# A change to a kernel

A Trainium2 kernel in raw Bass for eight cores. Each change is traced through the code before it is run; then its result is given, and at the end why.

## The inputs

From the reference program:

~~~python
kernel_name = 'mk_prb_d1_jaxref_2048_1bb340'
def setup_inputs(seed: int = 0):
    np.random.seed(seed)
    _w = jnp.asarray
    def _L0_attn_setup():
        import jax, jax.numpy as jnp
        import numpy as np
        D_MODEL = 2048
        B, L = (4, 2048)
        def _dwconv(x, w, b):
            y = jax.lax.conv_general_dilated(x, w, window_strides=(1,), padding=[(2, 0)], feature_group_count=x.shape[1], dimension_numbers=('NCH', 'OIH', 'NCH'))
            return y + b[None, :, None]
        key = jax.random.key(seed)
        ks = jax.random.split(key, 12)
        D = D_MODEL
        s = 0.02
        inp = {'u': jax.random.normal(ks[0], (B, L, D), jnp.float32), 'Wq': jax.random.normal(ks[1], (D, D), jnp.float32) * s, 'bq': jnp.zeros((D,), jnp.float32), 'Wk': jax.random.normal(ks[2], (D, D), jnp.float32) * s, 'bk': jnp.zeros((D,), jnp.float32), 'Wv': jax.random.normal(ks[3], (D, D), jnp.float32) * s, 'bv': jnp.zeros((D,), jnp.float32), 'convq_w': jax.random.normal(ks[4], (D, 1, 3), jnp.float32) * 0.5, 'convq_b': jnp.zeros((D,), jnp.float32), 'convk_w': jax.random.normal(ks[5], (D, 1, 3), jnp.float32) * 0.5, 'convk_b': jnp.zeros((D,), jnp.float32), 'ssm_kernel': jax.random.normal(ks[6], (D, L), jnp.float32) * 0.01, 'D_skip': jax.random.normal(ks[7], (D,), jnp.float32), 'Wo': jax.random.normal(ks[8], (D, D), jnp.float32) * s, 'bo': jnp.zeros((D,), jnp.float32)}
        return inp
    _L0_attn_in = _L0_attn_setup()
    def _L0_ffn_setup():
        import jax, jax.numpy as jnp
        import numpy as np
        D_MODEL = 2048
        D_FF = 8192
        BATCH = 4
        SEQ = 2048
        MAX_EXP = 4
        NUM_BITS = 8
        C_CHUNKS = 2
        SCALE = 0.1
        def _pow2_ternary(key, out_dim, in_dim, max_exp):
            k1, k2 = jax.random.split(key)
            t = jax.random.randint(k1, (out_dim, in_dim), -1, 2).astype(jnp.float32)
            e = jax.random.randint(k2, (out_dim, in_dim), 0, max_exp + 1).astype(jnp.float32)
            return t * jnp.exp2(-e)
        def _lookup_act(h):
            total_bits = NUM_BITS * C_CHUNKS
            qmax = 2 ** (total_bits - 1) - 1
            qmin = -2 ** (total_bits - 1)
            q = jnp.clip(jnp.round(h / SCALE), qmin, qmax)
            return jax.nn.gelu(q * SCALE)
        key = jax.random.key(seed)
        kx, k1, k2 = jax.random.split(key, 3)
        x = jax.random.normal(kx, (BATCH, SEQ, D_MODEL), dtype=jnp.float32)
        W1 = _pow2_ternary(k1, D_FF, D_MODEL, MAX_EXP)
        W2 = _pow2_ternary(k2, D_MODEL, D_FF, MAX_EXP)
        return {'x': x, 'W1': W1, 'W2': W2}
    _L0_ffn_in = _L0_ffn_setup()
    _d = {
        "L0_attn_u": _L0_attn_in["u"],
        "L0_attn_Wq": _L0_attn_in["Wq"],
        "L0_attn_bq": _L0_attn_in["bq"],
        "L0_attn_Wk": _L0_attn_in["Wk"],
        "L0_attn_bk": _L0_attn_in["bk"],
        "L0_attn_Wv": _L0_attn_in["Wv"],
        "L0_attn_bv": _L0_attn_in["bv"],
        "L0_attn_convq_w": _L0_attn_in["convq_w"],
        "L0_attn_convq_b": _L0_attn_in["convq_b"],
        "L0_attn_convk_w": _L0_attn_in["convk_w"],
        "L0_attn_convk_b": _L0_attn_in["convk_b"],
        "L0_attn_ssm_kernel": _L0_attn_in["ssm_kernel"],
        "L0_attn_D_skip": _L0_attn_in["D_skip"],
        "L0_attn_Wo": _L0_attn_in["Wo"],
        "L0_attn_bo": _L0_attn_in["bo"],
        "L0_ffn_W1": _L0_ffn_in["W1"],
        "L0_ffn_W2": _L0_ffn_in["W2"],
    }
    _x0 = _d["L0_attn_u"]
    _d["L0_attn_u"] = jax.random.normal(jax.random.fold_in(jax.random.key(seed), 1), (2, 4096, 2048), dtype=_x0.dtype)
    del _x0
    return _d
~~~

## The kernel

This version passes the check below. Parts that the changes do not touch are left out, as marked.

~~~python
import numpy as np
from contextlib import ExitStack
import concourse.bass as bass
import concourse.mybir as mybir
from concourse.bass_utils import run_bass_kernel_spmd
F32 = mybir.dt.float32
BF16 = mybir.dt.bfloat16
I16 = mybir.dt.int16
AF = mybir.ActivationFunctionType
OP = mybir.AluOpType
NCORES = 8
B, L, D, DFF, KLEN = 2, 4096, 2048, 8192, 2048
CPB = NCORES // B
NOWN = L // CPB
NT = 25
HIST = KLEN + 1
EC = D // 128
FC = DFF // 128
BL = 512
NB = (NOWN + KLEN) // BL
NW = NB - 1
GR = 4
GS = D // GR
MAGIC = 12582912.0
ROWS_B = 32
SEGS = [(0, 342, 0), (342, 684, 0), (684, 1025, 0), (1025, 1537, 1),
        (1537, 2049, 1), (2049, 2561, 2), (2561, 3073, 2)]
V_BQ, V_BK, V_BV, V_CQ, V_CK, V_CQB, V_CKB, V_VALID, V_ZMASK = (
    0, 16, 32, 48, 96, 144, 160, 176, 180)
NVEC = 184
HU = 1024
def make_tables():
    n = np.arange(256, dtype=np.float64)[:, None] + 0.5
    k = np.arange(256, dtype=np.float64)[None, :]
    dc = np.cos(np.pi * (2 * k + 1) / 512 * n)
    ds = -np.sin(np.pi * (2 * k + 1) / 512 * n)
    nh, kh = n[:128], k[:, :128]
    soc = np.cos(np.pi * (2 * kh + 1) / 256 * nh)
    sos = -np.sin(np.pi * (2 * kh + 1) / 256 * nh)
    sec = np.cos(np.pi * kh / 128 * nh)
# ... lines 41 to 43 left out
    for t in (dc, ds):
        for kt in range(2):
            for o in range(2):
                tiles.append(t[kt * 128:(kt + 1) * 128, o * 128:(o + 1) * 128])
    tiles += [soc, sos, sec, ses]
    for t in (dc, ds):
        for o in range(2):
            tiles.append(t[255:127:-1, o * 128:(o + 1) * 128])
    fwd = np.concatenate(tiles, axis=1).astype(np.float32)
    p = 512 + np.arange(512, dtype=np.float64)[None, :]
    kk = np.arange(128, dtype=np.float64)[:, None]
    inv = []
    for th in (2 * np.pi * (2 * kk + 1) / 1024, 2 * np.pi * (2 * (kk + 128) + 1) / 1024,
               2 * np.pi * (4 * kk + 2) / 1024, 2 * np.pi * kk / 256):
        inv.append(2.0 / 1024 * np.cos(th * (p + 1)))
        inv.append(-2.0 / 1024 * np.sin(th * (p + 1)))
    inv[6][0, :] = 1.0 / 1024
    inv[7][0, :] = (1.0 / 1024) * (-1.0) ** p[0]
    return fwd, np.concatenate(inv, axis=1).astype(np.float32)
T_DC, T_DS, T_SOC, T_SOS, T_SEC, T_SES, T_DCR, T_DSR = 0, 4, 8, 9, 10, 11, 12, 14
def row_layout(w):
    r = w.shape[0] // 128
    return np.ascontiguousarray(
        w.reshape(r, 128, 2, 8, 128).transpose(0, 2, 4, 3, 1).reshape(r, 2, 128, HU))
# ... lines 68 to 80 left out
    def cols(v):
        return v.reshape(16, 128).T
    cq, ck = f["L0_attn_convq_w"][:, 0, :], f["L0_attn_convk_w"][:, 0, :]
    vecs = np.concatenate(
        [cols(f["L0_attn_bq"]), cols(f["L0_attn_bk"]), cols(f["L0_attn_bv"])]
        + [cols(cq[:, j]) for j in range(3)] + [cols(ck[:, j]) for j in range(3)]
        + [cols(f["L0_attn_convq_b"]), cols(f["L0_attn_convk_b"])], axis=1)
# ... lines 88 to 106 left out
        src = max(t0 - HIST, 0)
# ... lines 108 to 121 left out
def build_nc():
    nc = bass.Bass("TRN2", target_bir_lowering=False)
    def din(name, shape):
        return nc.dram_tensor(name, list(shape), F32, kind="ExternalInput").ap()
    x_slab = din("x_slab", (NT * 128, D))
# ... lines 127 to 136 left out
    out = nc.dram_tensor("out", [NOWN, D], F32, kind="ExternalOutput").ap()
    kvw_sp = nc.dram_tensor("kvw_sp", [D, 2 * NW * BL], BF16, kind="Internal").ap()
    khat_sp = nc.dram_tensor("khat_sp", [GR, 9, 128, 4, GS], BF16, kind="Internal").ap()
    kvt_sp = nc.dram_tensor("kvt_sp", [5, 128, 10 * GS], BF16, kind="Internal").ap()
    a_sp = nc.dram_tensor("a_sp", [ROWS_B, 128, NOWN], BF16, kind="Internal").ap()
    with ExitStack() as S:
        def sem(name):
            return S.enter_context(nc.semaphore(name))
        def alloc(stack, name, cols, dt=BF16, **kw):
            return stack.enter_context(nc.sbuf_tensor("sb_" + name, [128, cols], dt, **kw))
        psum = S.enter_context(nc.psum_tensor("ps", [128, 4096], F32))
        def bank(i):
            return psum[:, 512 * i:512 * (i + 1)]
        vecs = alloc(S, "vecs", NVEC, F32)
# ... lines 151 to 157 left out
        SK = ExitStack()
# ... lines 159 to 162 left out
        KR = 5
        kst = [kvw[2][:, (4 + i) * GS:(5 + i) * GS] for i in range(KR)]
        dskb = kvw[2][0:1, 9 * GS:10 * GS]
        SA = ExitStack()
        high = alloc(SA, "high", 8 * 2050)
        hist3 = [t.rearrange("p (h t) -> p h t", h=8) for t in (low, high)]
        ring_a = ring + [ub[i].bitcast(BF16) for i in range(2)] + [
            alloc(SA, f"ringa{i}", HU) for i in range(2)]
        kp = [alloc(SA, f"kp{i}", 3076) for i in range(2)]
        vv = [alloc(SA, f"vv{i}", 3072) for i in range(2)]
        ident = alloc(SA, "ident", 128)
        bkg = alloc(SA, "bkg", 48, F32)
        bvg = alloc(SA, "bvg", 48, F32)
        st6 = [alloc(SA, f"st6{i}", 24, F32) for i in range(2)]
        NM = 4
        mvs = [alloc(SA, f"mvs{i}", 4, F32) for i in range(NM)]
        SL = ExitStack()
        xt = [alloc(SL, f"xt{i}", D, F32)[:, :] for i in range(3)]
        xt += [kvw[i].bitcast(F32)[:, 0:D] for i in range(2)]
        NX = len(xt)
        xnb = [alloc(SL, f"xnb{i}", D) for i in range(2)]
# ... lines 184 to 190 left out
        SB = ExitStack()
# ... lines 192 to 204 left out
        def prod_part(g, m, c):
            if c == 0 and g % 2 == 1:
                return pr1[:, 2 * m * GS:2 * (m + 1) * GS]
            return pr[:, (8 * m + 2 * c) * GS:(8 * m + 2 * c + 2) * GS]
# ... lines 209 to 222 left out
        for ec in range(16):
            units += [(d_wk[ec, 0], 4 * ec % 8), (d_wk[ec, 1], (4 * ec + 1) % 8),
                      (d_wv[ec, 0], (4 * ec + 2) % 8), (d_wv[ec, 1], (4 * ec + 3) % 8)]
        UB = len(units)
# ... lines 227 to 231 left out
        UD = len(units)
# ... lines 233 to 235 left out
        nload, before, seen = [], [], {}
        for i, (_, slot) in enumerate(units):
            phys = slot if slot < 4 else (slot if i < UB else slot + 4)
            nload.append(seen.get(phys, (0, None))[0] + 1)
            before.append(seen.get(phys, (0, None))[1])
            seen[phys] = (nload[i], i)
        def unit_tile(i):
            slot = units[i][1]
            return ring_a[slot] if i < UB else ring_d[slot]
        s_w = [sem(f"s_w{i}") for i in range(12)]
        def unit_sem(i):
            slot = units[i][1]
            return s_w[slot if slot < 4 else (slot if i < UB else slot + 4)]
        s_wu, s_wd = sem("s_wu"), sem("s_wd")
        s_vec, s_tab, s_idt, s_invt = sem("s_vec"), sem("s_tab"), sem("s_idt"), sem("s_invt")
        s_x = [sem(f"s_x{i}") for i in range(NX)]
        s_ln, s_rcp, s_rstd, s_nrm = sem("s_ln"), sem("s_rcp"), sem("s_rstd"), sem("s_nrm")
        s_tp, s_eva, s_evd = sem("s_tp"), sem("s_eva"), sem("s_evd")
        s_bias = sem("s_bias")
        s_kvmm, s_kvev = sem("s_kvmm"), sem("s_kvev")
        s_pad, s_dv, s_conv, s_kv, s_win = (
            sem("s_pad"), sem("s_dv"), sem("s_conv"), sem("s_kv"), sem("s_win"))
        s_kvst = sem("s_kvst")
        s_raw = sem("s_raw")
# ... lines 260 to 264 left out
        s_xmm, s_xev, s_kh, s_kh3 = sem("s_xmm"), sem("s_xev"), [sem("s_kh0"), sem("s_kh1")], sem("s_kh3")
        s_ta, s_tb, s_tc, s_td, s_p = sem("s_ta"), sem("s_tb"), sem("s_tc"), sem("s_td"), sem("s_p")
        s_imm, s_y2 = sem("s_imm"), sem("s_y2")
        s_qmm, s_qev, s_qa, s_q = sem("s_qmm"), sem("s_qev"), sem("s_qa"), sem("s_q")
        s_bq = sem("s_bq")
        s_fmm, s_fq, s_fz, s_gelu = sem("s_fmm"), sem("s_fq"), sem("s_fz"), sem("s_gelu")
        s_ast = [sem("s_ast0"), sem("s_ast1")]
        s_ald = sem("s_ald")
        s_bo = sem("s_bo")
        s_xr = [sem(f"s_xr{i}") for i in range(8)]
        s_dmm, s_xb, s_ob = sem("s_dmm"), sem("s_xb"), sem("s_ob")
        s_ost = [sem(f"s_ost{i}") for i in range(8)]
        tiles_of_seg = [3, 6, 8, 12, 16, 20, 24]
        pend = [(ec, kv, sg) for sg in range(7) for ec in range(2) for kv in range(2)]
        after_tile = []
        for k in range(NT):
            got = []
            while pend and len(got) < 2 and tiles_of_seg[pend[0][2]] <= k - 1:
                got.append(pend.pop(0))
            after_tile.append(got)
        after_tile[-1] += pend
        start_jobs = [j for got in after_tile for j in got]
        main_jobs = [(ec, kv, sg) for ec in range(2, 16) for kv in range(2) for sg in range(7)]
        akv = start_jobs + main_jobs
        aidx = {j: n for n, j in enumerate(akv)}
        kv_need = [1 + max(n for j, n in aidx.items() if j[0] == ec) for ec in range(16)]
        kjobs = [(g, j) for g in range(GR) for j in range(4)]
        NK = 8 * len(kjobs)
        kev_of = (1, 2, 3, 4, 5, 6, 8, 10)
        kev_entry = (1, 2, 3, 4, 5, 6, 7, 9, 10)
        entry_row = (0, 1, 2, 3, 4, 5, 6, 8, 7)
        ab_count = [n + sum(j == 0 for _, j in kjobs[:n]) for n in range(17)]
        def kst_free(E, e):
            if e >= KR:
                E.wait_ge(s_kst[e % KR], 16 * (e // KR))
        def seg_cols(sg, kv):
            s, e, _ = SEGS[sg]
            return (max(s, 1) if kv else s), e
        def unit_free(i):
            if i % 2 == 0:
                return s_wu, i // 2 + 1
            if i < UB:
                return s_kvmm, aidx[(i // 4, i // 2 % 2, 6)] + 1
            if i < UD:
                kind, r = jobs[(i - UB) // 2]
                return (s_qmm, 3 * r + 3) if kind == "Q" else (s_fmm, ftile[(r, 1)] + 1)
            p, q = (i - UD) // 40, (i - UD) % 40 // 2
            return (s_dmm, 8 * p + 8) if q == 19 else (s_wd, 19 * p + q + 1)
        def put_tokens(copy, half, k):
            src = bank(4 + 2 * (k % 2) + half).bitcast(BF16).rearrange("p (h t) -> p h t", h=8)
            h0, h1 = 8 * half, 8 * half + 8
            if k == 0:
                return copy(hist3[half][:, :, 0:1], src[:, :, 127:128])
            if k <= 16:
                last = copy(hist3[half][:, :, 128 * k - 127:128 * k + 1], src)
                if k == 16:
                    last = copy(own3[:, h0:h1, 0:2], src[:, :, 126:128])
                return last
            o = 2 + 128 * (k - 17)
            return copy(own3[:, h0:h1, o:o + 128], src)
        def seg_tokens(sg, kv, h):
            s, e = seg_cols(sg, kv)
            if s >= HIST:
                return own3[:, h, s - 2047:e - 2047]
            return hist3[h // 8][:, h % 8, s:e]
        arrive = [(n, (n - 3) % 3, "ahead") for n in range(3, 8)]
        arrive += [(n, n, "transpose") for n in range(3)]
# ... lines 332 to 340 left out
        frows = [r for kind, r in jobs if kind == "F"]
        ftile = {(r, tj): 2 * n + tj for n, r in enumerate(frows) for tj in range(2)}
        jt = [(kind, r, x) for kind, r in jobs for x in range(3 if kind == "Q" else 2)]
        jt_of = {t: n for n, t in enumerate(jt)}
        QSPAN = [(0, 342), (342, 684), (684, 1026)]
        def row_bank(t):
            return bank(jt_of[t] % 3)
        def inv_step(s):
            if s >= 4 and s % 4 < 2:
                return s // 4 - 1, s % 4
            return None
        def step_tiles(s):
            tiles = [("F", 2 * s, 0), ("F", 2 * s, 1), ("F", 2 * s + 1, 0), ("F", 2 * s + 1, 1)]
            nx = [3, 3, 2, 3] if s == 0 else [0, 0, 0, 3]
            if s + 1 < 16:
                tiles += [("Q", s + 1, x) for x in range(3)]
                nx += [2, 2, 3]
            return list(zip(tiles, nx if s + 2 < 16 else [0] * 7))
        blk = S.enter_context(nc.Block())
        @blk.gpsimd
        def _(E):
            E.dma_start(out=ident[:, :], in_=d_ident[:, :]).then_inc(s_idt, 16)
            def unit(i):
                if before[i] is not None:
                    E.wait_ge(*unit_free(before[i]))
                if i == UD + 4:
                    E.wait_ge(s_fmm, 2 * FC)
                E.dma_start(out=unit_tile(i)[:, :], in_=units[i][0]).then_inc(unit_sem(i), 16)
            def ssm_load(n):
                g, j = kjobs[n]
                if n >= 1:
                    E.wait_ge(s_fold, n)
                E.dma_start(out=raw, in_=d_ssm[g, j]).then_inc(s_raw, 16)
                if j == 0:
                    E.dma_start(out=dskb, in_=d_dskip[g]).then_inc(s_dsk, 16)
            for i in range(8):
                unit(i)
            E.wait_ge(s_nrm, 16)
            E.dma_start(out=fwdk[:, :], in_=d_fwd[:, :]).then_inc(s_tab, 16)
            ssm_load(0)
            nk = 1
            for pair in range(4, 32):
                if nk < 16 and 7 * (pair - 7) > 8 * (nk - 2) + 3:
                    ssm_load(nk)
                    nk += 1
                unit(2 * pair)
                unit(2 * pair + 1)
            for i in range(UB, len(units)):
                if i == UB + 12:
                    E.wait_ge(s_win, 16)
                    E.dma_start(out=invt[:, :], in_=d_inv[:, :]).then_inc(s_invt, 16)
                unit(i)
        @blk.sync
        def _(E):
            def x_tile(k):
                if k >= NX:
                    E.wait_ge(s_nrm, k - NX + 1)
                E.dma_start(out=xt[k % NX], in_=x_slab[k * 128:(k + 1) * 128, :]
                            ).then_inc(s_x[k % NX], 16)
            x_tile(0)
            E.dma_start(out=vecs[:, :], in_=d_vecs[:, :]).then_inc(s_vec, 16)
            for k in range(1, NT):
                x_tile(k)
            def kv_store(ec):
                E.wait_ge(s_win, ec + 1)
                E.dma_start(out=kvw_sp[ec * 128:(ec + 1) * 128, :], in_=wout[:, :]
                            ).then_inc(s_kvst, 16)
            def khat_store(m):
                n, r = m // 8, m % 8
                g, j = kjobs[n]
                for x in {6: (6,), 7: (7, 8)}.get(r, (r,)):
                    e = 9 * n + x
                    E.wait_ge(s_kev, 10 * n + kev_entry[x])
                    E.dma_start(out=khat_sp[g, entry_row[x], :, 3 - j, :], in_=kst[e % KR]
                                ).then_inc(s_kst[e % KR], 16)
            def transposed(n, home):
                g, i = n // 4, n % 4
                E.wait_ge(s_kvst, 16 * min(4 * (g + 1), 16))
                for w in range(NW):
                    for t in range(2):
# ... lines 421 to 433 left out
            def ahead(n):
                if n < 6:
                    E.wait_ge(s_kmm, NK)
                    E.wait_ge(s_kev, 160)
                    for x in range(KR):
                        E.wait_ge(s_kst[x], 16 * len(range(x, 144, KR)))
                else:
                    E.wait_ge(s_kvt[n - 6], 16)
                transposed(n, (n - 3) % 3)
            def put_by(n):
                E.wait_ge(s_kvw[(n - 3) % 3], ahead_at[n])
                E.dma_start(out=kvt_sp[n - 3], in_=kvw[(n - 3) % 3][:, :]).then_inc(s_kvt[n - 3], 16)
            def first(n):
                E.wait_ge(s_kvt[(3, 4, 2)[n]], 16)
                transposed(n, n)
            def later(n):
                done = n - 3
                step = 4 * (done // 4) + (1, 1, 2, 3)[done % 4]
                E.wait_ge(s_xmm, 10 * (step + 1))
                if n < 8:
                    E.wait_ge(s_kvt[n - 3], 16)
                    E.dma_start(out=kvw[n % 3][:, :], in_=kvt_sp[n - 3]).then_inc(s_kvw[n % 3], 16)
                else:
                    transposed(n, n % 3)
            for idx in range(len(main_jobs)):
                if idx < NK:
                    khat_store(idx)
# ... lines 461 to 474 left out
                    ahead(6)
                    put_by(5)
                elif (ec, t) == (13, 12):
                    ahead(7)
                    put_by(6)
                elif (ec, t) == (14, 4):
                    put_by(7)
                    first(0)
                elif (ec, t) == (14, 12):
                    first(1)
                elif (ec, t) == (15, 4):
                    first(2)
            E.wait_ge(s_kvmm, 14 * 16)
            for s in range(2):
                E.dma_start(out=kh[s].rearrange("p (r d) -> p r d", r=2),
                            in_=khat_sp[0, 2 * s:2 * s + 2].rearrange("r p j d -> p r (j d)")
                            ).then_inc(s_kh[s], 16)
            kv_store(15)
            for n in range(3, 16):
                later(n)
            E.wait_ge(s_y2, 32)
            E.wait_ge(s_imm, 32)
            E.wait_ge(s_gelu, 2 * ROWS_B)
            for i in range(2):
                E.wait_ge(s_ast[i], 16 * ROWS_B // 2)
# ... lines 500 to 504 left out
            for p in range(4):
                for tc in range(8):
                    if p >= 1:
                        E.wait_ge(s_ost[tc], 16 * p)
                    r0 = 127 + HIST + tc * 128
                    E.dma_start(out=xo[tc], in_=x_slab[r0:r0 + 128, p * 512:(p + 1) * 512]
                                ).then_inc(s_xr[tc], 16)
                for tc in range(8):
                    E.wait_ge(s_ob, 8 * p + tc + 1)
                    E.dma_start(out=out[tc * 128:(tc + 1) * 128, p * 512:(p + 1) * 512],
                                in_=xo[tc]).then_inc(s_ost[tc], 16)
            for tc in range(8):
                E.wait_ge(s_ost[tc], 16 * 4)
        @blk.tensor
        def _(E):
            def transposes(k):
                E.wait_ge(s_nrm, k + 1)
                for h in range(2):
                    if k >= 2:
                        E.wait_ge(s_eva if h == 0 else s_evd, k - 1)
                    dst = bank(4 + 2 * (k % 2) + h).bitcast(BF16)
                    for i in range(8):
                        c = (8 * h + i) * 128
                        tr = E.transpose(dst[:, i * 128:(i + 1) * 128],
                                         xnb[k % 2][:, c:c + 128], ident[:, :])
                    tr.then_inc(s_tp, 1)
            def kv_job(job):
                ec, kv, sg = job
                n = aidx[job]
                u = 4 * ec + 2 * kv
                s, e = seg_cols(sg, kv)
                if n >= 4:
                    E.wait_ge(s_kvev, n - 3)
                for h in range(16):
                    if h % 8 == 0:
                        E.wait_ge(unit_sem(u + h // 8), 16 * nload[u + h // 8])
                    mm = E.matmul(bank(n % 4)[:, :e - s],
                                  unit_tile(u + h // 8)[:, (h % 8) * 128:(h % 8 + 1) * 128],
                                  seg_tokens(sg, kv, h), start=(h == 0), stop=(h == 15))
                    if sg == 6 and h == 7:
                        mm.then_inc(s_wu, 1)
                mm.then_inc(s_kvmm, 1)
            def table(i):
                return fwdk[:, i * 128:(i + 1) * 128]
            def ssm_result(m):
                n, r = m // 8, m % 8
                if r == 0:
                    E.wait_ge(s_fold, n + 1)
                fo = fold[n % 2]
                a, b, c, d, sec, sos, soc, ses = (fo[:, q * GS:(q + 1) * GS] for q in range(8))
                terms = [[(T_DC, c), (T_DCR, d)], [(T_DS, a), (T_DSR, b)],
                         [(T_DC + 1, c), (T_DCR + 1, d)], [(T_DS + 1, a), (T_DSR + 1, b)],
                         [(T_SOC, soc)], [(T_SOS, sos)], [(T_SEC, sec)], [(T_SES, ses)]][r]
                if m >= 4:
                    E.wait_ge(s_kev, 10 * ((m - 4) // 8) + kev_of[(m - 4) % 8])
                for x, (t, src) in enumerate(terms):
                    mm = E.matmul(bank(4 + m % 4), table(t), src,
                                  start=(x == 0), stop=(x == len(terms) - 1))
                mm.then_inc(s_kmm, 1)
            E.wait_ge(s_idt, 16)
            for k in range(NT):
                transposes(k)
                for job in after_tile[k]:
                    need = tiles_of_seg[job[2]] + 1
                    E.wait_ge(s_eva, need)
                    E.wait_ge(s_evd, need)
                    kv_job(job)
            E.wait_ge(s_eva, NT)
            E.wait_ge(s_evd, NT)
            E.wait_ge(s_tab, 16)
            for idx, job in enumerate(main_jobs):
                kv_job(job)
                if idx < NK:
                    ssm_result(idx)
            def row_tile(t):
# ... lines 580 to 590 left out
                for h in range(16):
                    if h % 8 == 0 and x == 0:
                        E.wait_ge(unit_sem(u + h // 8), 16 * nload[u + h // 8])
                    mm = E.matmul(row_bank(t)[:, :e - s],
                                  unit_tile(u + h // 8)[:, (h % 8) * 128:(h % 8 + 1) * 128],
                                  own3[:, h, s:e], start=(h == 0), stop=(h == 15))
                    if last and h == 7:
                        mm.then_inc(s_wu, 1)
                mm.then_inc(s_qmm if kind == "Q" else s_fmm, 1)
            def forward(m):
                s, r, w = m // 10, m % 10 // NW, m % NW
                g, c = s // 4, s % 4
                if w == 0:
                    n = 4 * g + (r if c < 2 else c)
                    E.wait_ge(s_kvw[n % 3], landed[n])
                if m >= 3:
                    E.wait_ge(s_xev, m - 2)
                if c < 2:
                    src = kvw[(4 * g + r) % 3]
                    base = T_DC if r == 0 else T_DS
                    terms = [(base + 2 * t + c, src[:, (2 * w + t) * GS:(2 * w + t + 1) * GS])
                             for t in range(2)]
                else:
                    src = kvw[(4 * g + c) % 3]
                    base = T_SOC if c == 2 else T_SEC
                    terms = [(base + r, src[:, (2 * w + r) * GS:(2 * w + r + 1) * GS])]
                for x, (t, rhs) in enumerate(terms):
                    mm = E.matmul(bank(3 + m % 3), table(t), rhs,
                                  start=(x == 0), stop=(x == len(terms) - 1))
                mm.then_inc(s_xmm, 1)
            def inverse(g, m, h):
                n = 8 * g + 4 * m + h
                if n == 0:
                    E.wait_ge(s_invt, 16)
                if h == 0:
                    E.wait_ge(s_p, 2 * (4 * g + 3) + m + 1)
                if n >= 2:
                    E.wait_ge(s_y2, n - 1)
                for i in range(8):
                    part = prod_part(g, m, i // 2)
                    o = i % 2 * GS + h * 128
                    mm = E.matmul(bank(6 + n % 2), part[:, o:o + 128],
                                  invt[:, i * 512:(i + 1) * 512],
                                  start=(i == 0), stop=(i == 7))
                mm.then_inc(s_imm, 1)
            E.wait_ge(s_kvev, 14 * 16)
            E.wait_ge(s_kev, 160)
            for i in range(3):
                forward(i)
            m = 3
            for x in range(3):
                row_tile(("Q", 0, x))
                for _ in range(3):
                    forward(m)
                    m += 1
            for s in range(16):
                for i, (t, nx) in enumerate(step_tiles(s)):
                    row_tile(t)
                    if inv_step(s) and i < 4:
                        inverse(*inv_step(s), i)
                    for _ in range(nx):
                        forward(m)
                        m += 1
            for i, (kind, r) in enumerate(cjobs):
                for x in range(2):
                    row_tile((kind, r, x))
# ... lines 657 to 660 left out
            for p in range(4):
                for q in range(20):
                    us = [UD + 40 * p + 2 * q, UD + 40 * p + 2 * q + 1]
                    for u in us:
                        E.wait_ge(unit_sem(u), 16 * nload[u])
                    if p == 0 and q == 4:
                        E.wait_ge(s_ald, 16 * ROWS_B)
                        E.wait_ge(s_gelu, 2 * FC)
                    for tc in range(8):
# ... lines 670 to 674 left out
                        for x in range(4):
# ... lines 676 to 681 left out
                            mm = E.matmul(bank(tc), lhs,
                                          unit_tile(us[x // 2])[:, (x % 2) * 512:(x % 2 + 1) * 512],
                                          start=(ch == 0), stop=(ch == 79))
                            if tc == 7 and x == 1:
                                mm.then_inc(s_wu, 1)
                        if q == 19:
                            mm.then_inc(s_dmm, 1)
                        elif tc == 7:
                            mm.then_inc(s_wd, 1)
        @blk.scalar
        def _(E):
            def normalize(k):
                mv = mvs[k % NM]
                E.wait_ge(s_rcp, k + 1)
                if k >= 2:
                    E.wait_ge(s_tp, 2 * (k - 1))
                E.activation(mv[:, 2:3], mv[:, 2:3], AF.Sqrt).then_inc(s_rstd, 1)
                E.wait_ge(s_rstd, 2 * k + 1)
                E.activation(mv[:, 3:4], mv[:, 0:1], AF.Copy, scale=mv[:, 2:3]
                             ).then_inc(s_rstd, 1)
                E.wait_ge(s_rstd, 2 * k + 2)
                E.activation(xnb[k % 2][:, :], xt[k % NX], AF.Identity,
                             bias=mv[:, 3:4], scale=mv[:, 2:3]).then_inc(s_nrm, 1)
            def place(k):
                E.wait_ge(s_tp, 2 * k + 1)
                put_tokens(E.copy, 0, k).then_inc(s_eva, 1)
            def kv_out(job):
                ec, kv, sg = job
                n = aidx[job]
                g = SEGS[sg][2]
                s, e = seg_cols(sg, kv)
                E.wait_ge(s_kvmm, n + 1)
                if ec >= 2 and sg == 0:
                    E.wait_ge(s_conv if kv == 0 else s_kv, ec - 1)
                if kv == 0:
                    dst, bias = kp[ec % 2][:, 1 + s:1 + e], bkg
                else:
                    dst, bias = vv[ec % 2][:, s - 1:e - 1], bvg
                E.activation(dst, bank(n % 4)[:, :e - s], AF.Identity,
                             bias=bias[:, g * 16 + ec:g * 16 + ec + 1], scale=1.0
                             ).then_inc(s_kvev, 1)
            normalize(0)
            E.wait_ge(s_bias, 6)
            for k in range(NT):
                if k + 1 < NT:
                    normalize(k + 1)
                if k >= 1:
                    for job in after_tile[k - 1]:
                        kv_out(job)
                place(k)
            for job in after_tile[NT - 1]:
                kv_out(job)
            def ssm_out(m):
                n, r = m // 8, m % 8
                src = bank(4 + m % 4)
                zm = vecs[:, V_ZMASK:V_ZMASK + 1]
                E.wait_ge(s_kmm, m + 1)
                if r < 7:
                    e = 9 * n + r
                    kst_free(E, e)
                    E.copy(kst[e % KR], src).then_inc(s_kev, 1)
                if r == 6:
                    kst_free(E, e + 1)
                    E.activation(kst[(e + 1) % KR], src, AF.Copy, scale=zm).then_inc(s_kev, 1)
                if r == 7:
                    e = 9 * n + 7
                    E.wait_ge(s_kev, 10 * n + 8)
                    E.copy(kst[e % KR][0:1, :], src[0:1, :]).then_inc(s_kev, 1)
                    kst_free(E, e + 1)
                    E.activation(kst[(e + 1) % KR], src, AF.Copy, scale=zm).then_inc(s_kev, 1)
            for idx, job in enumerate(main_jobs):
                kv_out(job)
                if idx < NK:
                    ssm_out(idx)
            def q_out(r, x):
                s, e = QSPAN[x]
                src = row_bank(("Q", r, x))
                if x == 0:
                    if r >= 1:
# ... lines 761 to 765 left out
                def tap(j):
                    return vecs[:, V_CQ + 16 * j + r:V_CQ + 16 * j + r + 1]
                for j in range(2):
                    E.activation(aj[j][:, s:e], src[:, :e - s], AF.Copy, scale=tap(j))
                lo = s
                if x == 0:
                    for t in range(2):
                        E.activation(aj[2][:, 2 + t:3 + t], src[:, 2 + t:3 + t], AF.Identity,
                                     bias=bqt[:, 16 * t + r:16 * t + r + 1], scale=tap(2))
                    lo = 4
                E.activation(aj[2][:, lo:e], src[:, lo - s:e - s], AF.Identity,
                             bias=bqt[:, 32 + r:33 + r], scale=tap(2)).then_inc(s_qev, 1)
            def khat_load(s):
                g, c = s // 4, s % 4
                if s == 2:
                    for x in range(KR):
                        E.wait_ge(s_kst[x], 16 * len(range(x, 144, KR)))
                E.dma_start(out=kh[s % 2].rearrange("p (r d) -> p r d", r=2),
                            in_=khat_sp[g, 2 * c:2 * c + 2].rearrange("r p j d -> p r (j d)")
                            ).then_inc(s_kh[s % 2], 16)
                if c == 3:
                    E.dma_start(out=kh3[:, :], in_=khat_sp[g, 8].rearrange("p j d -> p (j d)")
                                ).then_inc(s_kh3, 16)
            def x_out(m):
                s, i = m // 10, m % 10
                if i == 0 and s >= 2:
                    E.wait_ge(s_tb, 2 * (s - 1))
                    khat_load(s)
                E.wait_ge(s_xmm, m + 1)
                E.copy(xc[s % 2][:, i * GS:(i + 1) * GS], bank(3 + m % 3)).then_inc(s_xev, 1)
            def gelu(r, tj):
                n = ftile[(r, tj)]
                E.wait_ge(s_fz, n + 1)
                if tj == 0 and 2 <= r < ROWS_B:
                    E.wait_ge(s_ast[r % 2], 16 * (r // 2))
                if r == ROWS_B and tj == 0:
                    E.wait_ge(s_xmm, 160)
                    E.wait_ge(s_p, 32)
                dst = ast[r % 2] if r < ROWS_B else arow[r]
                q = ub[n % 2].bitcast(I16).rearrange("p (n two) -> p n two", two=2)[:, :, 0]
                E.activation(dst[:, tj * 512:(tj + 1) * 512], q, AF.Gelu_apprx_tanh,
                             scale=0.1).then_inc(s_gelu, 1)
                if r < ROWS_B and tj == 1:
                    E.wait_ge(s_gelu, n + 1)
                    E.dma_start(out=a_sp[r], in_=ast[r % 2][:, :]).then_inc(s_ast[r % 2], 16)
# ... lines 811 to 818 left out
            for s in range(16):
                due = {1: [(2 * s, 0)], 2: [(2 * s, 1)], 3: [(2 * s + 1, 0)], 4: [(2 * s + 1, 1)]}
                for i, ((kind, r, x), nx) in enumerate(step_tiles(s)):
                    if kind == "Q":
                        q_out(r, x)
                    for _ in range(nx):
                        x_out(m)
                        m += 1
                    for t in due.get(i, []):
                        gelu(*t)
                if s == 15:
                    gelu(2 * s + 1, 1)
            for kind, r in cjobs:
                gelu(r, 0)
                gelu(r, 1)
        @blk.vector
        def _(E):
            E.wait_ge(s_vec, 16)
            for g in range(3):
                v = vecs[:, V_VALID + g:V_VALID + g + 1]
                E.tensor_scalar(bkg[:, g * 16:(g + 1) * 16], vecs[:, V_BK:V_BK + 16], v, None,
                                OP.mult).then_inc(s_bias, 1)
                E.tensor_scalar(bvg[:, g * 16:(g + 1) * 16], vecs[:, V_BV:V_BV + 16], v, None,
                                OP.mult).then_inc(s_bias, 1)
            for i in range(2):
                E.memset(kp[i][:, 0:1], 0.0).then_inc(s_pad, 1)
            def stats(k):
                st, mv, x = st6[k % 2], mvs[k % NM], xt[k % NX]
                E.wait_ge(s_x[k % NX], 16 * (k // NX + 1))
                if k >= NM:
                    E.wait_ge(s_nrm, k - NM + 1)
                for i in range(4):
                    b = E.bn_stats(st[:, 6 * i:6 * i + 6], x[:, 512 * i:512 * (i + 1)])
                b.then_inc(s_ln, 1)
                E.wait_ge(s_ln, 3 * k + 1)
                E.bn_aggr(mv[:, 0:2], st[:, :]).then_inc(s_ln, 1)
                E.wait_ge(s_ln, 3 * k + 2)
                E.tensor_scalar(mv[:, 1:2], mv[:, 1:2], 1e-5, None, OP.add)
                E.tensor_scalar(mv[:, 0:1], mv[:, 0:1], -1.0, None, OP.mult).then_inc(s_ln, 1)
                E.wait_ge(s_ln, 3 * k + 3)
                E.reciprocal(mv[:, 2:3], mv[:, 1:2]).then_inc(s_rcp, 1)
            def place(k):
                E.wait_ge(s_tp, 2 * k + 2)
                put_tokens(E.tensor_copy, 1, k).then_inc(s_evd, 1)
            stats(0)
            stats(1)
            for k in range(NT):
                if k + 2 < NT:
                    stats(k + 2)
                place(k)
            def bq(j):
                return bqt[:, 16 * j:16 * (j + 1)]
            def cq(j):
                return vecs[:, V_CQ + 16 * j:V_CQ + 16 * (j + 1)]
            vb = vecs[:, V_VALID + 1:V_VALID + 2]
            E.tensor_add(bq(2), cq(0), cq(1)).then_inc(s_bq, 1)
            E.wait_ge(s_bq, 1)
            E.scalar_tensor_tensor(bq(0), bq(2), vb, cq(2), OP.mult, OP.add)
            E.scalar_tensor_tensor(bq(1), cq(0), vb, cq(1), OP.mult, OP.add).then_inc(s_bq, 1)
            E.wait_ge(s_bq, 2)
            E.tensor_add(bq(2), bq(2), cq(2))
            E.tensor_add(bq(1), bq(1), cq(2)).then_inc(s_bq, 1)
            E.wait_ge(s_bq, 3)
            for j in range(3):
                E.tensor_mul(bq(j), bq(j), vecs[:, V_BQ:V_BQ + 16]).then_inc(s_bq, 1)
            E.wait_ge(s_bq, 6)
            E.tensor_add(bq(0), bq(0), vecs[:, V_CQB:V_CQB + 16]).then_inc(s_bq, 1)
            for j in range(1, 3):
                last = E.tensor_add(bq(j), bq(j), vecs[:, V_CQB:V_CQB + 16])
            last.then_inc(s_bq, 1)
            n_dv = [0]
            def kv_tile(ec):
                n = n_dv[0]
                k, v = kp[ec % 2], vv[ec % 2]
                def vec(j):
                    return vecs[:, V_CK + 16 * j + ec:V_CK + 16 * j + ec + 1]
                E.wait_ge(s_kvev, kv_need[ec])
                if ec == 0:
                    E.wait_ge(s_pad, 2)
                    E.wait_ge(s_nrm, NT)
                    E.wait_ge(s_tp, 2 * NT)
                E.tensor_scalar(k[:, 1:2], k[:, 1:2], vecs[:, V_VALID + 3:V_VALID + 4], None,
                                OP.mult).then_inc(s_dv, 1)
                if ec >= 1:
                    E.wait_ge(s_win, ec)
                E.tensor_scalar(t1[:, :], k[:, 2:3074], vec(2),
                                vecs[:, V_CKB + ec:V_CKB + ec + 1], OP.mult, OP.add
                                ).then_inc(s_dv, 1)
                E.wait_ge(s_dv, n + 2)
# ... lines 908 to 936 left out
            def ssm_fold(n):
# ... lines 938 to 940 left out
                if n < 2:
                    E.wait_ge(s_nrm, NT)
                if j == 0:
                    E.wait_ge(s_dsk, 16 * (g + 1))
# ... lines 945 to 948 left out
                H = 2 * GS
# ... lines 950 to 967 left out
            def q_tile(r):
                q = qy[:, r * NOWN:(r + 1) * NOWN]
                E.wait_ge(s_qev, 3 * (r + 1))
                E.tensor_add(q, aj[2][:, 2:1026], aj[1][:, 1:1025]).then_inc(s_qa, 1)
                E.wait_ge(s_qa, r + 1)
                E.tensor_add(q, q, aj[0][:, 0:1024]).then_inc(s_q, 1)
            def ffn_tile(r, tj):
                n = ftile[(r, tj)]
                u = ub[n % 2]
                E.wait_ge(s_fmm, n + 1)
                if n >= 2:
                    E.wait_ge(s_gelu, n - 1)
                E.tensor_scalar(u[:, :], row_bank(("F", r, tj)), 10.0, 32767.0, OP.mult, OP.min
                                ).then_inc(s_fq, 1)
                E.wait_ge(s_fq, n + 1)
                E.tensor_scalar(u[:, :], u[:, :], -32768.0, MAGIC, OP.max, OP.add
                                ).then_inc(s_fz, 1)
            ta3 = ta.rearrange("p (r d) -> p r d", r=2)
            tb3 = tb.rearrange("p (r d) -> p r d", r=2)
            def multiply(s, m):
# ... lines 988 to 991 left out
                W = 4 * GS
# ... lines 993 to 1025 left out
            def y2(g, m, h):
                n = 8 * g + 4 * m + h
                q = qy[:, (4 * g + h) * NOWN + m * 512:(4 * g + h) * NOWN + (m + 1) * 512]
                E.wait_ge(s_imm, n + 1)
                E.wait_ge(s_q, 4 * g + h + 1)
                E.tensor_mul(q, bank(6 + n % 2), q).then_inc(s_y2, 1)
# ... lines 1032 to 1067 left out
def kernel(**inputs):
    in_maps = prepare_in_maps(inputs)
    nc = build_nc()
    res = run_bass_kernel_spmd(nc, in_maps, core_ids=list(range(NCORES)))
    out = np.empty((B, L, D), dtype=np.float32)
    for c in range(NCORES):
        b = c // CPB
        t0 = NOWN * (c % CPB)
        out[b, t0:t0 + NOWN, :] = res.results[c]["out"]
    return out
~~~

## The check

Each version is built for the chip and then run in the instruction-level simulator with its race detector on. The run must end, and the outputs must be finite and agree with the reference within bounds. A version can fail by a data race, a semaphore race, a deadlock, NaN or inf, wrong values, a read of memory that it has not written, or a refusal by the build. The simulator fills memory that was never written with NaN and refuses most reads of bytes that still belong to an earlier tile.

## Change 1, to the kernel above

~~~diff
--- before.py
+++ after.py
@@ -25,6 +25,9 @@
 ROWS_B = 32
 SEGS = [(0, 342, 0), (342, 684, 0), (684, 1025, 0), (1025, 1537, 1),
         (1537, 2049, 1), (2049, 2561, 2), (2561, 3073, 2)]
+NSEG = len(SEGS)
+SEGS += [(0, 129, 0), (129, 257, 0)]
+SEGS += [(s, s + 256, (s - 1) // 1024) for s in range(257, 3073, 256)]
 V_BQ, V_BK, V_BV, V_CQ, V_CK, V_CQB, V_CKB, V_VALID, V_ZMASK = (
     0, 16, 32, 48, 96, 144, 160, 176, 180)
 NVEC = 184
@@ -274,17 +277,19 @@
         s_xr = [sem(f"s_xr{i}") for i in range(8)]
         s_dmm, s_xb, s_ob = sem("s_dmm"), sem("s_xb"), sem("s_ob")
         s_ost = [sem(f"s_ost{i}") for i in range(8)]
-        tiles_of_seg = [3, 6, 8, 12, 16, 20, 24]
-        pend = [(ec, kv, sg) for sg in range(7) for ec in range(2) for kv in range(2)]
-        after_tile = []
+        last_seg = [len(SEGS) - 1 if ec < 2 else NSEG - 1 for ec in range(16)]
+        tiles_of_seg = [(e + 126) // 128 for _, e, _ in SEGS]
+        start_jobs = [(ec, kv, sg) for sg in range(NSEG, len(SEGS))
+                      for ec in range(2) for kv in range(2)]
+        after_tile, done = [], 0
         for k in range(NT):
-            got = []
-            while pend and len(got) < 2 and tiles_of_seg[pend[0][2]] <= k - 1:
-                got.append(pend.pop(0))
-            after_tile.append(got)
-        after_tile[-1] += pend
-        start_jobs = [j for got in after_tile for j in got]
-        main_jobs = [(ec, kv, sg) for ec in range(2, 16) for kv in range(2) for sg in range(7)]
+            got = {0: 0, 1: 2, 2: 4, 3: 2, 4: 1}.get(k, 2)
+            got = got if k + 1 < NT else len(start_jobs) - done
+            after_tile.append(start_jobs[done:done + got])
+            done += got
+        for k, got in enumerate(after_tile):
+            assert all(tiles_of_seg[j[2]] <= k for j in got)
+        main_jobs = [(ec, kv, sg) for ec in range(2, 16) for kv in range(2) for sg in range(NSEG)]
         akv = start_jobs + main_jobs
         aidx = {j: n for n, j in enumerate(akv)}
         kv_need = [1 + max(n for j, n in aidx.items() if j[0] == ec) for ec in range(16)]
@@ -304,7 +309,7 @@
             if i % 2 == 0:
                 return s_wu, i // 2 + 1
             if i < UB:
-                return s_kvmm, aidx[(i // 4, i // 2 % 2, 6)] + 1
+                return s_kvmm, aidx[(i // 4, i // 2 % 2, last_seg[i // 4])] + 1
             if i < UD:
                 kind, r = jobs[(i - UB) // 2]
                 return (s_qmm, 3 * r + 3) if kind == "Q" else (s_fmm, ftile[(r, 1)] + 1)
@@ -314,7 +319,7 @@
             src = bank(4 + 2 * (k % 2) + half).bitcast(BF16).rearrange("p (h t) -> p h t", h=8)
             h0, h1 = 8 * half, 8 * half + 8
             if k == 0:
-                return copy(hist3[half][:, :, 0:1], src[:, :, 127:128])
+                return copy(hist3[half][:, :, 0:1], src[:, :, 0:1])
             if k <= 16:
                 last = copy(hist3[half][:, :, 128 * k - 127:128 * k + 1], src)
                 if k == 16:
@@ -397,9 +402,14 @@
                     E.wait_ge(s_nrm, k - NX + 1)
                 E.dma_start(out=xt[k % NX], in_=x_slab[k * 128:(k + 1) * 128, :]
                             ).then_inc(s_x[k % NX], 16)
-            x_tile(0)
+            E.dma_start(out=xt[0][0:1, :], in_=x_slab[127:128, :]).then_inc(s_x[0], 16)
+            x_tile(1)
             E.dma_start(out=vecs[:, :], in_=d_vecs[:, :]).then_inc(s_vec, 16)
-            for k in range(1, NT):
+            x_tile(2)
+            E.wait_ge(s_w[1], 16)
+            x_tile(3)
+            E.wait_ge(s_w[3], 16)
+            for k in range(4, NT):
                 x_tile(k)
             def kv_store(ec):
                 E.wait_ge(s_win, ec + 1)
@@ -523,10 +533,11 @@
                     if k >= 2:
                         E.wait_ge(s_eva if h == 0 else s_evd, k - 1)
                     dst = bank(4 + 2 * (k % 2) + h).bitcast(BF16)
+                    rows = 1 if k == 0 else 128
                     for i in range(8):
                         c = (8 * h + i) * 128
-                        tr = E.transpose(dst[:, i * 128:(i + 1) * 128],
-                                         xnb[k % 2][:, c:c + 128], ident[:, :])
+                        tr = E.transpose(dst[:, i * 128:i * 128 + rows],
+                                         xnb[k % 2][0:rows, c:c + 128], ident[0:rows, 0:rows])
                     tr.then_inc(s_tp, 1)
             def kv_job(job):
                 ec, kv, sg = job
@@ -541,7 +552,7 @@
                     mm = E.matmul(bank(n % 4)[:, :e - s],
                                   unit_tile(u + h // 8)[:, (h % 8) * 128:(h % 8 + 1) * 128],
                                   seg_tokens(sg, kv, h), start=(h == 0), stop=(h == 15))
-                    if sg == 6 and h == 7:
+                    if sg == last_seg[ec] and h == 7:
                         mm.then_inc(s_wu, 1)
                 mm.then_inc(s_kvmm, 1)
             def table(i):
@@ -691,7 +702,8 @@
         @blk.scalar
         def _(E):
             def normalize(k):
-                mv = mvs[k % NM]
+                rows = 1 if k == 0 else 128
+                mv = mvs[k % NM][0:rows, :]
                 E.wait_ge(s_rcp, k + 1)
                 if k >= 2:
                     E.wait_ge(s_tp, 2 * (k - 1))
@@ -700,7 +712,7 @@
                 E.activation(mv[:, 3:4], mv[:, 0:1], AF.Copy, scale=mv[:, 2:3]
                              ).then_inc(s_rstd, 1)
                 E.wait_ge(s_rstd, 2 * k + 2)
-                E.activation(xnb[k % 2][:, :], xt[k % NX], AF.Identity,
+                E.activation(xnb[k % 2][0:rows, :], xt[k % NX][0:rows, :], AF.Identity,
                              bias=mv[:, 3:4], scale=mv[:, 2:3]).then_inc(s_nrm, 1)
             def place(k):
                 E.wait_ge(s_tp, 2 * k + 1)
@@ -721,14 +733,17 @@
                              bias=bias[:, g * 16 + ec:g * 16 + ec + 1], scale=1.0
                              ).then_inc(s_kvev, 1)
             normalize(0)
+            normalize(1)
             E.wait_ge(s_bias, 6)
             for k in range(NT):
-                if k + 1 < NT:
+                if 5 <= k < NT - 1:
                     normalize(k + 1)
                 if k >= 1:
                     for job in after_tile[k - 1]:
                         kv_out(job)
                 place(k)
+                if 1 <= k < 5:
+                    normalize(k + 1)
             for job in after_tile[NT - 1]:
                 kv_out(job)
             def ssm_out(m):
@@ -833,17 +848,9 @@
                 gelu(r, 1)
         @blk.vector
         def _(E):
-            E.wait_ge(s_vec, 16)
-            for g in range(3):
-                v = vecs[:, V_VALID + g:V_VALID + g + 1]
-                E.tensor_scalar(bkg[:, g * 16:(g + 1) * 16], vecs[:, V_BK:V_BK + 16], v, None,
-                                OP.mult).then_inc(s_bias, 1)
-                E.tensor_scalar(bvg[:, g * 16:(g + 1) * 16], vecs[:, V_BV:V_BV + 16], v, None,
-                                OP.mult).then_inc(s_bias, 1)
-            for i in range(2):
-                E.memset(kp[i][:, 0:1], 0.0).then_inc(s_pad, 1)
             def stats(k):
-                st, mv, x = st6[k % 2], mvs[k % NM], xt[k % NX]
+                rows = 1 if k == 0 else 128
+                st, mv, x = st6[k % 2][0:rows, :], mvs[k % NM][0:rows, :], xt[k % NX][0:rows, :]
                 E.wait_ge(s_x[k % NX], 16 * (k // NX + 1))
                 if k >= NM:
                     E.wait_ge(s_nrm, k - NM + 1)
@@ -851,7 +858,7 @@
                     b = E.bn_stats(st[:, 6 * i:6 * i + 6], x[:, 512 * i:512 * (i + 1)])
                 b.then_inc(s_ln, 1)
                 E.wait_ge(s_ln, 3 * k + 1)
-                E.bn_aggr(mv[:, 0:2], st[:, :]).then_inc(s_ln, 1)
+                E.bn_aggr(mv[:, 0:2], st).then_inc(s_ln, 1)
                 E.wait_ge(s_ln, 3 * k + 2)
                 E.tensor_scalar(mv[:, 1:2], mv[:, 1:2], 1e-5, None, OP.add)
                 E.tensor_scalar(mv[:, 0:1], mv[:, 0:1], -1.0, None, OP.mult).then_inc(s_ln, 1)
@@ -862,7 +869,20 @@
                 put_tokens(E.tensor_copy, 1, k).then_inc(s_evd, 1)
             stats(0)
             stats(1)
-            for k in range(NT):
+            E.wait_ge(s_vec, 16)
+            for g in range(3):
+                v = vecs[:, V_VALID + g:V_VALID + g + 1]
+                E.tensor_scalar(bkg[:, g * 16:(g + 1) * 16], vecs[:, V_BK:V_BK + 16], v, None,
+                                OP.mult).then_inc(s_bias, 1)
+                E.tensor_scalar(bvg[:, g * 16:(g + 1) * 16], vecs[:, V_BV:V_BV + 16], v, None,
+                                OP.mult).then_inc(s_bias, 1)
+            for i in range(2):
+                E.memset(kp[i][:, 0:1], 0.0).then_inc(s_pad, 1)
+            place(0)
+            place(1)
+            stats(2)
+            stats(3)
+            for k in range(2, NT):
                 if k + 2 < NT:
                     stats(k + 2)
                 place(k)
~~~

### Trace

1. The hunks, in diff order.
   - `SEGS` grows after `NSEG = 7`: two short entries, then one per 256 columns.
   - `last_seg`, `tiles_of_seg`, `start_jobs`, `after_tile` and `main_jobs` are rebuilt. They feed `akv`, `aidx`, `kv_need`, banks `n % 4`, `s_kvmm` and `s_kvev`.
   - `unit_free` uses `last_seg` (`s_kvmm`).
   - `put_tokens` for k=0 reads column 0 instead of 127.
   - Sync loads one row for tile 0 and adds waits on `s_w[1]` and `s_w[3]`.
   - `transposes`, `normalize` and `stats` use one row for k=0 (`xnb`, `mvs`, `st6`, banks 4 and 5).
   - `kv_job` increments `s_wu` at `last_seg[ec]`.
   - Scalar normalizes tile 1 early and moves `normalize(k + 1)` behind `place(k)` for k=1 to 4.
   - Vector moves the bias block behind `stats(1)`, then runs `place(0)`, `place(1)`, `stats(2)`, `stats(3)`.

2. Segments. `range(257, 3073, 256)` starts at 257 and ends at 2817, which is 11 entries, so indices 7 to 19 are 13 start segments. Groups by `(s - 1) // 1024`: 769 gives 0, 1025 gives 1, 1793 gives 1, 2049 gives 2. The group borders 1025 and 2049 are those of the old list. The segment ending at 2049 uses `hist3` (s=1793 < HIST); 2049 onward uses `own3`. Coverage is 0 to 3073 without gaps, each at most 256 columns wide, so it fits a bank. For kv=1 the first segment is 1 to 129. This closes.

3. Schedule. `tiles_of_seg`: e=129 gives 1, 257 gives 2, 513 gives 4, 3073 gives 24. Tile k fills columns 128k-127 to 128k, so those tiles suffice. There are 52 start jobs. After k=1 two are done, after 2 six, after 3 eight, after 4 nine, then 2k+1. At k=6 jobs 11 and 12 run; job 12 is segment 10, e=769, tile 6. At k=24 jobs 47 to 51 run, with segments 18 and 19. The assertion holds.

4. Could the start loop deadlock? A PE job in `after_tile[k]` waits for `s_eva` and `s_evd` of at most k+1, hence `place(k)`. Scalar reaches `place(k)` after `kv_out` for `after_tile[k-1]`, which are PE jobs already issued.
   - k=2: jobs 4 and 5 wait `s_kvev` for 1 and 2, given by `kv_out` of jobs 0 and 1 before Scalar `place(2)`.
   - k=24: job 51 waits 48, given by `kv_out(47)` after the Scalar loop; job 47 precedes it on PE.
   - `normalize(k+1)` waits `s_tp` 2k, which is `transposes(k-1)`, before the jobs of `after_tile[k-1]`.
   - At start, `normalize(1)` needs `s_rcp` 2 from `stats(1)`, and Vector needs only x tiles 0 and 1. `place(1)` on Vector needs `s_tp` 4, which needs `s_nrm` 2. Then `stats(2)` feeds `normalize(2)`.

   Scalar normalizes 2 to 5 in the k=1..4 branch and 6 to 24 in the other, each once. No cycle.

5. Sync's new waits. `E.wait_ge(s_w[1], 16)` is met by unit 1, one of the eight that gpsimd issues ungated. Could a second increment of `s_w[1]` meet it? Unit 9 waits for `s_kvmm` at job (0, 0, 19), which needs tile 24, and `x_tile(24)` is issued behind this wait. Unit 11 stands likewise for `s_w[3]`. Closed.

6. One-row tile 0. The DMA fills `xt[0][0:1, :]` from slab row 127; `stats(0)`, `normalize(0)` and the transpose touch row 0 only. The transpose writes [128, 1] per block from a [1, 128] input with `ident[0:1, 0:1]`, and `put_tokens` reads column 0 of each block. The Trainium skill's PSUM page says an odd-count 2-byte transpose also zeroes the next half-word; that is column 1, which nobody reads for k=0. `x_tile(5)` refills `xt[0]` after `s_nrm` 1, and `stats(5)` waits for 32 on `s_x[0]`. `stats(4)` reuses `mvs[0]` after `s_nrm` 1. All partitions start at 0. Nothing unwritten is read.

7. The bias block now sits behind `stats(1)`; it keeps `E.wait_ge(s_vec, 16)`, and Scalar keeps `E.wait_ge(s_bias, 6)` before the first `kv_out`. The `memset` of `kp[i][:, 0:1]` is disjoint from `kp[...][:, 1 + s:1 + e]`, and `kv_tile(0)` keeps `s_pad` 2. Closed.

8. Weight slots. `s_wu` rises once per (ec, kv) at its last segment: start order gives (0,0), (0,1), (1,0), (1,1), so counts 1 to 4 match units 0, 2, 4, 6. Main jobs keep ec then kv order with segment 6 last. Odd units use `aidx` of `last_seg`. Closed.

9. Job count against literals elsewhere. Before: 4 · 7 = 28 start jobs plus 14 · 2 · 7 = 196, total 224 = 14 · 16. Now: 52 + 196 = 248. Two printed lines still hold the old total: PE `E.wait_ge(s_kvev, 14 * 16)` before `forward`, and Sync `E.wait_ge(s_kvmm, 14 * 16)` before the `kh` loads. The diff touches neither.

10. Does the PE wait still hold anything? The last kv job is n=247, bank 247 % 4 = 3. Its own wait is `s_kvev` ≥ 244, so the later wait for 224 is already met. Jobs 244 to 247 may still be unread in banks 0 to 3. PE next runs `forward(0)`: m=0, bank `3 + m % 3` = 3, `start=True`, and no `s_xev` wait as m < 3. Scalar's `kv_out(247)` waits `s_kvmm` 248 and then reads bank 3.

11. Does another wait order the two? `E.wait_ge(s_kev, 160)` comes from `ssm_out`, only for idx < 128 of the 196 main jobs, so it ends long before `kv_out(247)`. `forward(0)` waits `s_kvw[0]` at `landed[0]`; that tile is loaded by `first(0)` at (14, 4), through `transposed`, whose `s_kvst` wait is 64 for group 0, the first four ec. Part of `transposed` and the code forming `landed` are left out, but no printed part ties tile 0 to the last evacuation. Even if that load were late, its chain runs through earlier ec stores. So nothing shown orders the write of bank 3 after the read.

12. The same gap goes further. `row_tile(("Q", 0, 0))` writes bank 0, where job 244 sat; `row_tile` is partly left out. Sync's `s_kvmm` 224 is now met with 24 jobs outstanding, main index 171, ec 14, so the `kh` loads may start while PE still reads the token buffers; the place of `kh` is left out, so that part remains open. The Trainium skill's PSUM page says a TensorE write and a ScalarE read of one bank and quadrant at once is a collision.

13. Weighing. The new start schedule, one-row tile and weight bookkeeping close. The unchanged total 14 · 16 does not: `forward(0)` writes bank 3 with nothing ordering it behind Scalar's read in `kv_out(247)`. A race detector should report this regardless of timing; the possible `kh` overlap is of the same class. The forecast is a data race.

Verdict before the run: it fails with a data race (chance of passing: 4 in 100).

### Result

The version failed with a data race.

~~~text
RaceCondition: Single-core race (core 0)
WRITE(sb_kh0) without proper synchronization with prior op READ(sb_high) which is PE instruction #4350, but this WRITE is only synchronized with PE instructions through #4336. The current op is SDMA packets on HWDGE queue of SP (qSPDynamicHW) engines 0,1,2,3,4,5,6,7,8,9,10,11,12,13,14,15 (#270 on engine 0).
Prior Instruction I-7021 :  PE Matmult out=[dt.float32@ps_set+1024:[[4096, 128], [1, 342]]] in=[dt.bfloat16@sb_high_set+10250:[[16400, 128], [1, 342]], dt.bfloat16@sb_ub1_set+640:[[1024, 128], [1, 128]]] start_tensor_calc=False stop_tensor_calc=False tile_size=(128, 128) tile_position=(0, 0) 
Current Instruction I-1336 :  SP DMACopy out=[dt.bfloat16@sb_kh0_set:[[4096, 128], [2048, 2], [1, 2048]]] in=[dt.bfloat16@khat_sp_set:[[2048, 128], [262144, 2], [1, 2048]]] queue=qSPDynamicHW mode=Copy oob_is_err=True cce_op=AluOpType.bypass single_packet=False ant_dge_precooked=True  update:S[s_kh0]+=16
~~~

## Trying a fix

Steps 9 and 12 found it: the `sb_kh0` load passes at `s_kvmm` 224 of 248. The read of `sb_high`, PE #4350, is h=13 of job 234, (15, 0, 0), in bank 2; #4336 ends job 233. The `s_kvev` wait of steps 9 to 11 needs the same total.

~~~diff
--- before.py
+++ after.py
@@ -495,5 +495,5 @@
                 elif (ec, t) == (15, 4):
                     first(2)
-            E.wait_ge(s_kvmm, 14 * 16)
+            E.wait_ge(s_kvmm, len(akv))
             for s in range(2):
                 E.dma_start(out=kh[s].rearrange("p (r d) -> p r d", r=2),
@@ -645,5 +645,5 @@
                                   start=(i == 0), stop=(i == 7))
                 mm.then_inc(s_imm, 1)
-            E.wait_ge(s_kvev, 14 * 16)
+            E.wait_ge(s_kvev, len(akv))
             E.wait_ge(s_kev, 160)
             for i in range(3):
~~~

`len(akv)` is 52 + 196 = 248, so the `kh` loads follow every kv matmul and `forward(0)` follows every kv evacuation. Neither wait adds a cycle: PE issues all 248 jobs without needing those loads, and Scalar drains them without `forward`. No memory or semaphore is added. The remaining risk is an old total in a left-out line, or a later fault that the first one hid. Chance of passing: 88 in 100.

The patched version passed the check.

The run confirms that `len(akv)` in both waits lets this version pass; the patched version was not run on a chip. The patch cures the fault at its source and undoes no line of the change. Both waits again cover every K/V job, as they did before the change. The `s_kvev` hunk was not run alone, so its share is not proven.

## Why change 1 failed

The rule comes from the kernel's own counts: a wait for "all jobs done" must hold the total of the increments to its semaphore, which for `s_kvmm` and `s_kvev`, with 1 per job, is the number of jobs. Before the change, 28 + 196 = 224 = `14 * 16` made both waits complete, and that protected the tokens and the banks.

A chip could be harmed too: the code lets a DMA overwrite tokens that PE may still be reading, and the Trainium skill's architecture page says that the engines run in parallel and synchronize only through semaphores.

The trace in hindsight. The forecast of a data race was right. Steps 9 and 12 decided it, and both hold.

The recounts of steps 2, 3, 8 and 10 agree: last segment 19, jobs 47 to 51 at k=24, `s_wu` counts 1 to 4, job 247 in bank 3.

Step 13 ranked the bank 3 race in `forward(0)` above the "possible `kh` overlap"; the message reports the `kh` overlap. That result settles step 12's open doubt about where `kh` lies. Step 12's 24 outstanding jobs hold for the `s_kvmm` wait alone; the message shows Sync ordered through job 233, so 14 jobs, 234 to 247, were left open. The extra reach likely comes through `kv_store(14)` and `s_win`, in lines left out.

No run reported the bank 3 pair; the patched version's `s_kvev` wait for 248 orders it. Steps 11 and 12 leaned partly on left-out lines of `transposed`, `landed` and `row_tile`.

To carry over. When a change alters how many jobs increment a semaphore, search for every wait that still holds the old total, and check which buffers and PSUM banks are reused behind it.
